# A change to a kernel

A Trainium2 kernel in raw Bass. Each change is traced through the code before it is run; then its result is given, and at the end why.

## The inputs

From the reference program:

~~~python
kernel_name = 'mk_xattn_ffn_d1_seqx_r4_39d8c2'
~~~

The reference program's inputs, by name, type and shape:

~~~text
x: float32 [8, 512, 256]
ctx_1024: float32 [8, 64, 256]
mask_BxS2_bf1: bool [8, 64]
L0_xattn_Wq: float32 [256, 1024]
L0_xattn_Wk: float32 [256, 1024]
L0_xattn_Wv: float32 [256, 1024]
L0_xattn_Wo: float32 [1024, 256]
L0_xattn_inv_temp: float32 [16]
L0_ffn_ln1_g: float32 [256]
L0_ffn_ln1_b: float32 [256]
L0_ffn_ln2_g: float32 [256]
L0_ffn_ln2_b: float32 [256]
L0_ffn_wq: float32 [256, 256]
L0_ffn_bq: float32 [256]
L0_ffn_wk: float32 [256, 256]
L0_ffn_bk: float32 [256]
L0_ffn_wv: float32 [256, 256]
L0_ffn_bv: float32 [256]
L0_ffn_wo: float32 [256, 256]
L0_ffn_bo: float32 [256]
L0_ffn_gate_w: float32 [256, 8]
L0_ffn_gate_b: float32 [8]
L0_ffn_w1: float32 [8, 256, 1024]
L0_ffn_b1: float32 [8, 1024]
L0_ffn_w2: float32 [8, 1024, 256]
L0_ffn_b2: float32 [8, 256]
~~~

## The kernel

This version passes the check below. Parts that the changes do not touch are left out, as marked.

~~~python
from contextlib import ExitStack
import concourse.bass as bass
from concourse import mybir
F32 = mybir.dt.float32
F32R = mybir.dt.float32r
I32 = mybir.dt.int32
U32 = mybir.dt.uint32
U8 = mybir.dt.uint8
ALU = mybir.AluOpType
ACT = mybir.ActivationFunctionType
AX = mybir.AxisListType
P = 128
B, S, DM = 8, 512, 256
KT = DM // P
H, CK = 16, 64
HP = H // 2
PAIRS = CK // 2
NH, D = 16, 16
NT = S // P
TILES = B * NT
TOK = B * S
E, FF = 8, 1024
# ... lines 23 to 25 left out
G = NH // 4
VC = 32
# ... lines 28 to 30 left out
COLS = {}
for _name, _n in (("temp", HP), ("ln1_g", KT), ("ln1_b", KT), ("bq", KT), ("bk", KT), ("bv", KT),
# ... lines 33 to 84 stand in the diff
        first = min((d for d in due if d[0] is not None), key=lambda d: d[0])
        first[0] = next(first[1], None)
NCONST = 12
VX_EARLY, VX, VF = 14, 37, 8
PX_EARLY, PX, PF = 3, 27, 8
W1COLS = KT * FF + FT
DCON = {}
for _name, _n in (("before", P), ("ones", P), ("order", E), ("steps", TILES), ("starts", ETILES + 1), ("tile", ETILES), ("row", P), ("part", 1),
                  ("token", TILES)):
# ... lines 94 to 97 left out
def at(i, per, count):
    return i * per + (count + 1)
def program(nc, x, ctxT, maskb, wqT, wk, wv, wo, cols, fwq, fwk, fwv, fwo, bo, gate_w, gate_b,
            w1b, w2t, b2, ident_in, dcon_in, out):
    ctx = ExitStack()
    with ctx:
# ... lines 104 to 117 left out
        parts_d = dram("parts_d", (4, NH * D, S))
# ... lines 119 to 125 left out
        gb_b = sb("gb_b", [P, E])
        wqT_s = sb("wqT_s", [P, HP, DM])
        wo_s = sb("wo_s", [P, HP, DM])
        fw = {n: sb("f" + n, [P, KT, DM]) for n in ("q", "k", "v", "o")}
        gw = sb("gw", [P, KT, E])
        logits = sb("logits", [P, TILES * E])
        zrow = sb("zrow", [NT * 4, P])
        def cv(name, n):
            return col[:, COLS[name][0] + n:COLS[name][0] + n + 1]
# ... lines 135 to 139 left out
        M = sa("M", [P, KT, H * CK])
        VW = sa("VW", [P, HP, DM])
# ... lines 142 to 145 left out
        xn = sa("xn", [P, NT, DM])
# ... lines 147 to 162 left out
        pT = sa("pT", [P, HP * P])
# ... lines 164 to 169 left out
        yn = sa("yn", [P, DM])
        hnT = sa("hnT", [P, KT, S])
        parts = sa("parts", [P, 2, 2, S], F32R)
        qs = sa("qs", [P, 4 * NSLOT, S], F32R)
        ks = sa("ks", [P, 4 * NSLOT, S], F32R)
        v32 = sa("v32", [P, NT, NH, VC])
        nmax = sa("nmax", [P, 2, 4 * NT])
        cT = sa("cT", [NT * 4, P], F32R)
        pt = sa("pt", [P, 2, 4, S])
# ... lines 179 to 181 left out
        oT = sa("oT", [P, KT, P])
# ... lines 183 to 187 left out
        xyf = sa("xyf", [P, 2, 2 * DM])
        row = sa("row", [P, 2, 2 * DM])
        znT = sa("znT", [P, KT, P])
# ... lines 191 to 196 left out
        fr = [bank(f"fr{n}") for n in range(NFR)]
# ... lines 198 to 208 left out
        xs_full, xt_full, fr_full, o_full = lsem("xs_full"), lsem("xt_full"), lsem("fr_full"), lsem("o_full")
        xs_emptied = [lsem(f"xs_emptied{n}") for n in range(2)]
        xt_emptied, o_emptied = lsem("xt_emptied"), lsem("o_emptied")
        fr_emptied = [lsem(f"fr_emptied{n}") for n in range(NFR)]
# ... lines 213 to 219 left out
        part_hi, parts_stored = lsem("part_hi"), [lsem(f"parts_stored{n}") for n in range(2)]
        stack_loaded = [lsem(f"stack_loaded{n}") for n in range(NSLOT)]
        xy_stored, xyf_loaded = [[lsem(f"{name}{n}") for n in range(2)] for name in ("xy_stored", "xyf_loaded")]
        c_loaded = lsem("c_loaded")
# ... lines 224 to 236 left out
        def xs_written(eng, i, u):
            eng.wait_ge(xs_full, at(i, len(XS), XS_N[u] + 1))
        def xs_read(eng, i, u):
            n = XS_N[u]
            eng.wait_ge(xs_emptied[n % 2], at(i, len(XS) // 2, n // 2 + 1))
        def xt_written(eng, i, u):
# ... lines 243 to 257 stand in the diff
                    eng.sem_inc(q, 1)
            @start.sync
            def _(sp):
# ... lines 261 to 270 left out
            @start.gpsimd
            def _(pool):
# ... lines 273 to 290 stand in the diff
                sp.dma_start(dst, src).then_inc(const_loaded, 16)
            sp.dma_start(pre_ctx, ctxT.rearrange("(k p) n -> p k n", p=P)).then_inc(proj_loaded, 16)
            sp.dma_start(pre_w[0], wk.rearrange("(k p) n -> p k n", p=P)).then_inc(proj_loaded, 16)
            sp.dma_start(pre_w[1], wv.rearrange("(k p) n -> p k n", p=P)).then_inc(proj_loaded, 16)
# ... lines 295 to 304 left out
            for n in range(2 * HP):
                sp.wait_ge(kv_copied[n % 2], n // 2 + 1)
                sp.dma_start((kT_d, vT_d)[n % 2][n // 2], pre_out[(n // 2) % 2][n % 2])\
                  .then_inc(kv_stored[n % 2][(n // 2) % 2], 16)
            for q in kv_stored[0] + kv_stored[1]:
                sp.wait_ge(q, 16 * HP // 2)
            sp.wait_ge(zeroed, 2)
            sp.dma_start(rows_d[TOK:TOK + 1, :].rearrange("o (a c) -> (o a) c", c=P), zrow[0:4, :])\
# ... lines 313 to 320 stand in the diff
                for dst, src in ((kbd, kT_d), (vbd, vT_d)):
                    for hh in range(2):
                        r = slice(CK * hh, CK * hh + CK)
                        sp.dma_start(dst[r, :, r],
                                     src[:, r, bass.ds(b * CK, CK)].rearrange("h p s -> p h s"))\
                          .then_inc(kbd_loaded, 16)
                yield RESID[3] + 1.5
                if not isinstance(b, int) or b > 0:
                    sp.wait_ge(xt_emptied, at(b, len(XT), XT_N["av", 3] + 1 - len(XT)))
# ... lines 330 to 369 stand in the diff
            def load_xy(i):
                for t in range(NT):
                    yield at_tail(max(t - 1, 0)) - 6.0 if t < 2 else at_tail(t - 2) + 4.4
                    for q in xy_stored:
                        sp.wait_ge(q, at(i, 32, 32))
                        hold()
                    sp.wait_ge(res_ready, at(i, NT, max(t - 1, 0)))
                    hold()
                    sp.dma_start(xyf[:, t % 2, :], xy_d[bass.ds(i * S + t * P, P), :]).then_inc(xyf_loaded[t % 2], 16)
            def store_rows(i):
                for t in range(NT):
                    yield at_tail(t) + 5.4
                    sp.wait_ge(res_ready, at(i, NT, t + 1))
                    hold()
# ... lines 384 to 393 stand in the diff
        @block.tensor
        def _(pe):
            def mm(o, l, r, first=True, last=True):
                return pe.matmul(o, l, r, start=first, stop=last)
# ... lines 398 to 412 left out
            def xs_slot(i, u):
                n = XS_N[u]
                pe.wait_ge(xs_emptied[n % 2], at(i, len(XS) // 2, n // 2))
                return xs[n % 2]
            def xt_slot(i, u):
# ... lines 418 to 429 stand in the diff
                    mt, half = c // 2, c % 2
                    for j in range(4):
                        hp = 4 * half + j
# ... lines 433 to 439 stand in the diff
                        ins = mm(o[:, j * DM:(j + 1) * DM], vbd[:, hp, :], wo_s[:, hp, :])
                    ins.then_inc(xs_full, 1)
            def x_scores(i, t):
                yield SCORE[t]
                pe.wait_ge(xn_ready, at(i, NT, t + 1))
                o = xt_slot(i, ("xn", t))
                for k in range(KT):
                    ins = tr(o[:, k * P:(k + 1) * P], xn[:, t, k * P:(k + 1) * P])
                ins.then_inc(xt_full, 1)
                for half in range(2):
                    yield SCORE[t] + 1.0 + 1.8 * half
                    if half == 0:
                        xt_read(pe, i, ("xn", t))
                    o = xs_slot(i, ("sc", t, half))
                    if t == 0 and half == 0:
                        xs_read(pe, i, ("M", 3))
                    for k in range(KT):
                        ins = mm(o[:, :], xnT[:, k, :], M[:, k, half * 512:(half + 1) * 512], k == 0, k == KT - 1)
                    ins.then_inc(xs_full, 1)
            def x_pT(i, t):
                for half in range(2):
                    yield PT[t] + 0.9 * half
                    if half == 0:
                        pe.wait_ge(p_ready, at(i, NT, t + 1))
                    o = xs_slot(i, ("pT", t, half))
                    for j in range(4):
                        h0 = 8 * half + 2 * j
                        ins = tr(o[:, j * P:(j + 1) * P], m[:, h0:h0 + 2, :].rearrange("p h c -> p (h c)"))
                    ins.then_inc(xs_full, 1)
                yield PT[t] + 2.2
                o = xt_slot(i, ("av", t))
                xs_read(pe, i, ("pT", t, 1))
                for hp in range(HP):
                    ins = mm(o[:, 0:DM], pT[:, hp * P:(hp + 1) * P], VW[:, hp, :], hp == 0, hp == HP - 1)
                ins.then_inc(xt_full, 1)
            def y_turn(i, t):
                yield YTURN[t]
                pe.wait_ge(yn_ready, at(i, NT, t + 1))
                o = xt_slot(i, ("yn", t))
                for k in range(KT):
# ... lines 480 to 510 stand in the diff
                    ins.then_inc(fr_full, 1)
            def first_pass(i, g):
# ... lines 513 to 524 stand in the diff
                tr(o[0:4 * NT, 0:P], nmax[:, g % 2, :]).then_inc(fr_full, 1)
            def second_pass(i, g):
# ... lines 527 to 533 stand in the diff
                    mm(o[:, :], ks[:, sl, t * P:(t + 1) * P], qs[:, sl, :]).then_inc(fr_full, 1)
            def pv(i, g):
                for t in range(NT):
                    yield at_pv(g, t)
                    fr_read(pe, i, ("st", g, 4 * t + 3))
                    if t == 0:
                        pe.wait_ge(o_emptied, at(i, G, g))
# ... lines 541 to 564 left out
            def gate(i, t):
# ... lines 566 to 570 left out
                ins.then_inc(fr_full, 1)
                yield FR_AT["gate", t]
                o = fr_slot(i, ("gate", t))
                fr_read(pe, i, ("zT", t))
# ... lines 575 to 584 stand in the diff
                if bias is None:
                    return act.activation(o, src, ACT.Copy, scale=scale)
                return act.activation(o, src, ACT.Identity, scale=scale, bias=bias)
# ... lines 588 to 593 left out
                   .then_inc(kv_copied[0], 1)
            act.wait_ge(consts_ready, 2)
# ... lines 596 to 614 stand in the diff
                yield SCORE[t] + 0.5
                xt_written(act, i, ("xn", t))
                copy(xnT[:, :, :].rearrange("p k c -> p (k c)"), xt[:, 0:DM]).then_inc(xt_emptied, 1)
                for half in range(2):
                    u = ("sc", t, half)
                    yield SCORE[t] + 1.9 + 1.8 * half
                    xs_written(act, i, u)
                    if t > 0 and half == 0:
                        act.wait_ge(s_ready, at(i, NT, t))
                    copy(sraw[:, half * 512:(half + 1) * 512], xs[XS_N[u] % 2][:, :])\
                        .then_inc(xs_emptied[XS_N[u] % 2], 1)
            def negate(i, t):
# ... lines 627 to 633 left out
            def exponent(i, t):
# ... lines 635 to 637 left out
                act.activation(ev, ev, ACT.Exp).then_inc(e_ready, 1)
            def pT_out(i, t):
                for half in range(2):
                    u = ("pT", t, half)
                    yield PT[t] + 0.5 + 0.9 * half
                    xs_written(act, i, u)
# ... lines 644 to 650 stand in the diff
                copy(xy[:, t % 2, DM:2 * DM], x1, r[:, 0:1], r[:, 2:3]).then_inc(y_ready, 1)
                if t > 0:
                    xt_written(act, i, ("yn", t - 1))
                copy(yn[:, :], x1, r[:, 1:2], r[:, 3:4]).then_inc(yn_ready, 1)
            def y_out(b, t, i):
                yield YTURN[t] + 0.5
                if t == 0 and i is not None:
                    fr_written(act, i, ("v", NT - 1))
                xt_written(act, b, ("yn", t))
                for k in range(KT):
                    ins = copy(hnT[:, k, t * P:(t + 1) * P], xt[:, k * P:(k + 1) * P], cv("ln1_g", k), cv("ln1_b", k))
                ins.then_inc(xt_emptied, 1)
# ... lines 663 to 686 stand in the diff
                    u = ("st", g, n)
                    yield FR_AT[u] + 0.3
# ... lines 689 to 703 stand in the diff
                if g > 0:
                    fr_written(act, i, ("ot", g - 1))
                copy(osb[:, :], ob[:, :]).then_inc(o_emptied, 1)
            def tail_out(i, t):
                u = ("oT", t)
# ... lines 709 to 716 stand in the diff
                act.wait_ge(rows_stored[t % 2], at(i, 8 * NT, 16 * (t // 2)))
                copy(row[:, t % 2, 0:DM], z[:, t % 2, :], zr[:, t % 2, 0:1], zr[:, t % 2, 1:2]).then_inc(zn_ready, 1)
                u = ("zT", t)
# ... lines 720 to 731 stand in the diff
            def step(part, i, ins):
                signal, per = (vf_step, VF) if part == "f" else (vx_step, VX)
                steps[part] += 1
                ins.then_inc(signal, 1)
                dve.wait_ge(signal, at(i, per, steps[part]))
# ... lines 737 to 743 left out
            nc.vector.tensor_scalar(col[:, t0[0]:t0[0] + t0[1]], col[:, t0[0]:t0[0] + t0[1]], CK ** -0.5, None,
                                    ALU.mult).then_inc(consts_ready, 1)
            nc.vector.tensor_scalar(bias_m[:, :], mask_u[:, :], 1.0, MASKED, ALU.subtract, ALU.mult)\
              .then_inc(consts_ready, 1)
            for n in range(HP):
                dve.wait_ge(kv_full, 2 * n + 2)
                if n >= 2:
# ... lines 751 to 757 stand in the diff
                step("xe", i, ins)
                dve.wait_ge(xr_ready, at(i, NT, 0))
# ... lines 760 to 816 left out
            def residual(i, t, part):
# ... lines 818 to 821 left out
                nc.vector.tensor_tensor(xy[:, t % 2, 0:DM], xt[:, 0:DM], xb[:, t, :], ALU.add).then_inc(xt_emptied, 1)
                xt_read(dve, i, ("av", t))
                dve.wait_ge(yr_ready, at(i, NT, t))
                stats(part, i, xy[:, t % 2, 0:DM], ystat[:, :], ymv[:, :]).then_inc(ymv_ready, 1)
            def x_early(b):
# ... lines 827 to 860 stand in the diff
                fr_written(dve, i, u)
# ... lines 862 to 869 stand in the diff
            def gate(i, t):
# ... lines 871 to 883 stand in the diff
            gp = nc.gpsimd
            gp.memset(qs[:, :, :].bitcast(F32), 0.0)
            gp.memset(ks[:, :, :].bitcast(F32), 0.0).then_inc(p_set, 1)
            gp.memset(mhalf[:, :], -0.5)
            gp.memset(v32[:, :, :, :], 0.0).then_inc(p_set, 1)
            pool.wait_ge(p_set, 2)
            gp.memset(ks[4 * D:4 * D + 1, :, :].bitcast(F32), 1.0).then_inc(p_set, 1)
            pool.wait_ge(p_set, 3)
            gp.memset(v32[:, :, :, D:D + 1], 1.0).then_inc(zeroed, 1)
# ... lines 893 to 895 left out
            def hold():
                pool.sem_inc(p_gate, 1)
            def step(part, i, ins):
                signal, per = (pf_step, PF) if part == "f" else (px_step, PX)
                steps[part] += 1
                ins.then_inc(signal, 1)
                pool.wait_ge(signal, at(i, per, steps[part]))
                hold()
            def inv_std(part, i, o, var, tmp):
# ... lines 905 to 911 stand in the diff
                step("xe", i, gp.tensor_tensor(yv[:, 0:NT], xmv[:, :, 0], xr[:, :, 0], ALU.mult))
                gp.tensor_scalar(xr[:, :, 1], yv[:, 0:NT], -1.0, None, ALU.mult).then_inc(xr_ready, NT)
# ... lines 914 to 930 left out
            def keep_top(i, t):
# ... lines 932 to 934 left out
                gp.tensor_tensor(m[:, :, :], m[:, :, :], e[:, :, :], ALU.mult).then_inc(em_ready, 1)
            def weights(i, t):
                yield DENOM[t] + 2.8
                pool.wait_ge(rden_ready, at(i, NT, t + 1))
# ... lines 939 to 945 stand in the diff
                hold()
                r = yr[:, t % 2, :]
                step("xl", i, inv_std("xl", i, r[:, 0:1], ymv[:, 1:2], yv[:, 0:1]))
                step("xl", i, gp.tensor_scalar(yv[:, 1:2], ymv[:, 1:2], r[:, 0:1], r[:, 0:1], ALU.mult, ALU.mult))
                step("xl", i, inv_std("xl", i, yv[:, 2:3], yv[:, 1:2], yv[:, 3:4]))
# ... lines 951 to 957 stand in the diff
            def x_early(b):
# ... lines 959 to 965 stand in the diff
                        + [part(b, t) for t in range(NT) for part in (y_factors, y_bias)])
# ... lines 967 to 975 left out
            def residual_row(i, t):
                yield FR_AT["wo", t] + 2.8
                fr_read(pool, i, ("wo", t))
                pool.wait_ge(rows_stored[t % 2], at(i, 8 * NT, 16 * (t // 2)))
# ... lines 980 to 989 stand in the diff
        dcon = sb("dcon", [P, NDCON])
# ... lines 991 to 998 left out
        base = sb("base", [P, E])
        slot = sb("slot", [P, TILES])
# ... lines 1001 to 1008 left out
        rows = sb("rows", [P, 2, 2 * DM])
# ... lines 1010 to 1015 left out
        ot = sb("ot", [P, 2, DM])
# ... lines 1017 to 1036 left out
        def _(dve):
            count = [0]
# ... lines 1039 to 1047 left out
            settle(v.tensor_tensor(ow[:, :, :], oh[:, :, :], dc("order").unsqueeze(1).to_broadcast((P, TILES, E)),
                                   ALU.mult))
# ... lines 1050 to 1099 left out
            settle(v.tensor_scalar(wix, wix, float(P), dc("part"), ALU.mult, ALU.add))
# ... lines 1101 to 1170 left out
        def _(act):
            def turned_to(j, q):
                act.wait_ge(turned[q], reads(j, 1, 1))
                for k in range(KT):
                    ins = act.activation(znT2[:, q, k, :], ET[q][:, k * P:(k + 1) * P], ACT.Identity,
                                         scale=cv("ln2_g", k), bias=cv("ln2_b", k))
# ... lines 1177 to 1268 left out
~~~

## The check

Each version is built for the chip and then run in the instruction-level simulator with its race detector on. The run must end, and the outputs must be finite and agree with the reference within bounds. A version can fail by a data race, a semaphore race, a deadlock, NaN or inf, wrong values, a read of memory that it has not written, or a refusal by the build. The simulator fills memory that was never written with NaN and refuses most reads of bytes that still belong to an earlier tile.

## Change 1, to the kernel above

~~~diff
--- before.py
+++ after.py
@@ -33,52 +33,69 @@
                   ("ln2_g", KT), ("ln2_b", KT)):
     COLS[_name] = sum(n for _, n in COLS.values()), _n
 NCOLS = sum(n for _, n in COLS.values())
-STEP = (1.3, 1.3, 1.3, 0.6)
-START = (34.0, 57.0, 80.0, 103.0)
+HEAD = (86.0, 88.0, 90.0, 92.0)
+FIRST = (98.0, 0.65)
+CT0 = 1.0
+VPROJ = 2.0
+START = (6.0, 30.0, 54.0, 78.0)
+STEP = (1.4, 1.4, 1.4, 0.6)
 LEAD = 3
-def at_proj(name, n):
-    return {"q": 1.8 * n, "k": 3.6 + 1.8 * n, "v": 7.2 + 0.9 * n}[name]
+TAIL = (91.0, 2.6)
+TAIL_IN = (1.2, 5.3, 6.6)
+FOLD = 79.0
+STATS = 81.0
+SCORE = (86.5, 90.5, 112.0, 16.0)
+SPLIT = (92.0, 107.5, 6.0, 32.0)
+PIECE = ((93.5, 1.0), (109.0, 0.75), (8.0, 1.8), (34.0, 2.1))
+SHIFT = (94.0, 112.0, 8.1, 36.0)
+MASK = (106.0, 2.1, 30.0, 60.0)
+DENOM = (109.5, 5.0, 34.0, 63.5)
+PT = (113.5, 9.0, 38.0, 68.0)
+RESID = (117.5, 13.0, 43.0, 73.0)
+YTURN = (8.2, 18.5, 47.0, 78.0)
+Y_STORE = (12.0, 24.0, 50.0, 80.0)
+LATE = 200.0
+X_LATE = (False, False, False, True)
+XS_AT = {("M", c): FOLD + 0.85 * c for c in range(4)} | {("VW", c): FOLD + 3.5 + 0.85 * c for c in range(4)}
+XT_AT = {}
+for _t in range(NT):
+    for _h in range(2):
+        XS_AT["sc", _t, _h] = SCORE[_t] + 1.0 + 1.8 * _h + LATE * (_t > 2)
+        XS_AT["pT", _t, _h] = PT[_t] + 0.9 * _h + LATE * (_t > 0)
+    XT_AT |= {("xn", _t): SCORE[_t] + LATE * (_t > 2), ("av", _t): PT[_t] + 2.2 + LATE * (_t > 0),
+              ("yn", _t): YTURN[_t] + LATE}
+XS, XT = sorted(XS_AT, key=XS_AT.get), sorted(XT_AT, key=XT_AT.get)
+XS_N = {u: n for n, u in enumerate(XS)}
+XT_N = {u: n for n, u in enumerate(XT)}
 def at_s(g, n):
-    return 19.0 + 0.65 * n if g == 0 else START[g - 1] + STEP[g - 1] * (n - LEAD) - 0.1
+    return FIRST[0] + FIRST[1] * n if g == 0 else START[g - 1] + STEP[g - 1] * (n - LEAD) - 0.1
 def at_st(g, n):
     return START[g] + STEP[g] * n
 def at_pv(g, t):
     return at_st(g, 4 * t + 3) + (1.5 * STEP[g] if t < NT - 1 else 0.9)
 def at_ct(g):
-    return 30.0 if g == 0 else at_st(g - 1, 15) + 0.3
+    return CT0 if g == 0 else at_st(g - 1, 15) + 0.3
 def at_ot(g):
     return at_pv(g, NT - 1) + 2.0
 def at_tail(t):
-    return 117.5 + 2.6 * t
-SPLIT = (99.5, 114.2, 1.8, 27.0)
-PIECE = ((101.0, 1.0), (118.0, 0.9), (3.5, 1.3), (30.0, 2.6))
-MASK = (113.0, 0.3, 20.5, 61.5)
-DENOM = (116.5, 5.0, 25.0, 66.0)
-SCORE = (94.0, 98.2, 119.0, 20.0)
-PT = (121.5, 10.3, 31.0, 72.0)
-YTURN = (9.3, 19.0, 42.0, 84.0)
-RESID = (127.5, 16.3, 38.0, 79.0)
-SHIFT = (101.2, 120.0, 9.0, 30.0)
-XS = [("M", c) for c in range(4)] + [("VW", c) for c in range(4)]
-XS += [("sc", t, h) for t in (0, 1, 2) for h in range(2)]
-XS += [("pT", 0, h) for h in range(2)] + [("pT", 1, h) for h in range(2)] + [("sc", 3, h) for h in range(2)]
-XS += [("pT", t, h) for t in (2, 3) for h in range(2)]
-XT = [("xn", 0), ("xn", 1), ("xn", 2), ("av", 0), ("yn", 0), ("av", 1), ("yn", 1), ("xn", 3),
-      ("av", 2), ("yn", 2), ("av", 3), ("yn", 3)]
-FR_AT = {(name, n): at_proj(name, n) for name, count in (("q", 2), ("k", 2), ("v", NT)) for n in range(count)}
+    return TAIL[0] + TAIL[1] * t
+FR_HEAD = {("q", 0): HEAD[0], ("k", 0): HEAD[1], ("q", 1): HEAD[2], ("k", 1): HEAD[3]}
+FR_HEAD |= {("s", 0, n): at_s(0, n) for n in range(16)}
+FR_BODY = {("v", t): VPROJ + 0.9 * t for t in range(NT)}
 for _g in range(G):
-    FR_AT |= {("s", _g, n): at_s(_g, n) for n in range(16)} | {("st", _g, n): at_st(_g, n) for n in range(16)}
-    FR_AT |= {("ct", _g): at_ct(_g), ("ot", _g): at_ot(_g)}
+    FR_BODY |= {("s", _g, n): at_s(_g, n) for n in range(16) if _g > 0} | {("st", _g, n): at_st(_g, n) for n in range(16)}
+    FR_BODY |= {("ct", _g): at_ct(_g), ("ot", _g): at_ot(_g)}
 for _t in range(NT):
-    FR_AT |= {("oT", _t): at_tail(_t), ("wo", _t): at_tail(_t) + 1.2, ("zT", _t): at_tail(_t) + 5.3,
-              ("gate", _t): at_tail(_t) + 6.6}
-FR = sorted(FR_AT, key=FR_AT.get)
-XS_N = {u: n for n, u in enumerate(XS)}
-XT_N = {u: n for n, u in enumerate(XT)}
-FR_N = {u: n for n, u in enumerate(FR)}
+    FR_BODY |= {("oT", _t): at_tail(_t), ("wo", _t): at_tail(_t) + TAIL_IN[0], ("zT", _t): at_tail(_t) + TAIL_IN[1],
+                ("gate", _t): at_tail(_t) + TAIL_IN[2]}
+FR_AT = FR_HEAD | FR_BODY
 NFR = 4
-assert len(XS) % 2 == 0 and len(FR) % NFR == 0
+FR_N, FR_HEAD_N, FR_BODY_N = [{u: n for n, u in enumerate(sorted(places, key=places.get))}
+                              for places in (FR_AT, FR_HEAD, FR_BODY)]
+assert len(XS) % 2 == 0 and len(FR_AT) % NFR == 0 and len(FR_HEAD) % NFR == 0
+STACK = 16 * 9
 NSLOT = 3
+SLOT = (0, 1, 2, 1)
 def weave(*streams):
     due = [[next(s, None), s] for s in streams]
     while any(place is not None for place, _ in due):
@@ -243,15 +260,19 @@
             eng.wait_ge(xt_full, at(i, len(XT), XT_N[u] + 1))
         def xt_read(eng, i, u):
             eng.wait_ge(xt_emptied, at(i, len(XT), XT_N[u] + 1))
+        def fr_place(i, u):
+            if u in FR_HEAD:
+                return FR_HEAD_N[u] if isinstance(i, int) and i == 0 else len(FR_HEAD) - len(FR_AT) + FR_N[u]
+            return len(FR_HEAD) + (FR_BODY_N if isinstance(i, int) and i == B - 1 else FR_N)[u]
         def fr_written(eng, i, u):
-            eng.wait_ge(fr_full, at(i, len(FR), FR_N[u] + 1))
+            eng.wait_ge(fr_full, at(i, len(FR_AT), fr_place(i, u) + 1))
         def fr_read(eng, i, u):
-            n = FR_N[u]
-            eng.wait_ge(fr_emptied[n % NFR], at(i, len(FR) // NFR, n // NFR + 1))
-        def fr_bank(u):
-            return fr[FR_N[u] % NFR]
-        def fr_sem(u):
-            return fr_emptied[FR_N[u] % NFR]
+            n = fr_place(i, u)
+            eng.wait_ge(fr_emptied[n % NFR], at(i, len(FR_AT) // NFR, n // NFR + 1))
+        def fr_bank(i, u):
+            return fr[fr_place(i, u) % NFR]
+        def fr_sem(i, u):
+            return fr_emptied[fr_place(i, u) % NFR]
         with nc.Block() as start:
             def raise_to_one(eng, share):
                 for q in started[share::5]:
@@ -273,18 +294,15 @@
                 raise_to_one(pool, 4)
         block_ctx = ExitStack()
         block = block_ctx.enter_context(nc.Block())
-        def iterations(eng, F, x_early, x_late):
-            def run(f=None, late=None, early=None):
-                streams = []
-                for part in (f and F(*f), late and x_late(*late), early and x_early(*early)):
-                    streams += part if isinstance(part, (list, tuple)) else [part] if part else []
-                weave(*streams)
-            run(early=(0,))
-            run(late=(0,), early=(1,))
+        def iterations(eng, body, head, x_early, x_late):
+            def run(*parts):
+                weave(*(stream for part in parts for stream in part))
+            run(x_early(0))
+            run(x_late(0), head(0), x_early(1))
             with eng.Fori(0, B - 2) as i:
-                run(f=(i,), late=(i + 1, i), early=(i + 2,))
-            run(f=(B - 2,), late=(B - 1, B - 2))
-            run(f=(B - 1,))
+                run(body(i), head(i + 1, i), x_late(i + 1, i), x_early(i + 2))
+            run(body(B - 2), head(B - 1, B - 2), x_late(B - 1, B - 2))
+            run(body(B - 1))
         @block.sync
         def _(sp):
             def cload(dst, src):
@@ -313,8 +331,8 @@
               .then_inc(scratch_set, 16)
             def hold():
                 sp.sem_inc(sp_gate, 1)
-            def x_early(b):
-                yield 70.0
+            def x_loads(b):
+                yield FOLD - 14.0
                 if not isinstance(b, int) or b > 0:
                     sp.wait_ge(xs_full, at(b, len(XS), XS_N["VW", 3] + 1 - len(XS)))
                     hold()
@@ -330,40 +348,45 @@
                     hold()
                 sp.dma_start(xb[:, :, :], x[bass.ds(b, 1)].rearrange("a (t p) d -> p (a t) d", p=P))\
                   .then_inc(x_loaded, 16)
-            def x_late(b, i=None):
+            def y_stores(b):
                 for t in range(NT):
-                    yield (5.0, 22.0, 44.0, 86.0)[t]
+                    yield Y_STORE[t]
                     sp.wait_ge(yb_ready, at(b, NT, t + 1))
                     hold()
                     sp.dma_start(xy_d[bass.ds(b * S + t * P, P), :], xy[:, t % 2, :]).then_inc(xy_stored[t % 2], 16)
             def store_parts(i):
-                for n, u in enumerate((("q", 0), ("q", 1), ("k", 0), ("k", 1))):
+                for n, u in enumerate((("q", 0), ("k", 0), ("q", 1), ("k", 1))):
                     yield FR_AT[u] + 2.8
-                    base, mt = 2 * (n // 2), n % 2
+                    base, mt = 2 * (u[0] == "k"), u[1]
+                    if n == 0:
+                        sp.wait_ge(stack_loaded[SLOT[3]], at(i, 2 * STACK, 0))
+                        hold()
                     fr_read(sp, i, u)
-                    for j in range(2):
-                        sp.dma_start(parts_d[base + j, mt * P:(mt + 1) * P, :],
-                                     parts[:, n % 2, j, :].bitcast(F32)).then_inc(parts_stored[n % 2], 16)
-                for q in parts_stored:
-                    sp.wait_ge(q, at(i, 64, 64))
                     hold()
-            def load_stack(i, g, place):
-                slot = g % NSLOT
+                    sp.dma_start(parts_d[base:base + 2, mt * P:(mt + 1) * P, :].rearrange("j p s -> p j s"),
+                                 parts[:, n % 2, :, :].bitcast(F32)).then_inc(parts_stored[n % 2], 16)
+            def load_stack(i, g, place, after=None):
+                slot = SLOT[g]
                 sl = slice(4 * slot, 4 * slot + 4)
                 yield place
-                if g >= NSLOT:
-                    fr_written(sp, i, ("st", g - NSLOT, 15))
-                for dst, order in ((qs, (0, 0, 1, 1)), (ks, (2, 3, 2, 3))):
-                    for r, part in enumerate(order):
-                        src = parts_d[part, 64 * g:64 * g + 64, :].rearrange("(h d) s -> d h s", d=D)
-                        sp.dma_start(dst[D * r:D * r + D, sl, :].bitcast(F32), src)\
-                          .then_inc(stack_loaded[slot], 16)
+                if after is not None:
+                    fr_written(sp, *after)
+                    hold()
+                for q in parts_stored:
+                    sp.wait_ge(q, at(i, 32, 16 + 16 * (g // 2)))
+                    hold()
+                def rows(part):
+                    return parts_d[part, 64 * g:64 * g + 64, :].rearrange("(h d) s -> d h s", d=D)
+                for r, part in enumerate((0, 0, 1, 1)):
+                    sp.dma_start(qs[D * r:D * r + D, sl, :].bitcast(F32), rows(part)).then_inc(stack_loaded[slot], 16)
+                for r, part in enumerate((2, 3, 2, 3)):
+                    sp.dma_start(ks[D * r:D * r + D, sl, :].bitcast(F32), rows(part)).then_inc(stack_loaded[slot], 16)
                 sp.dma_start(qs[4 * D:4 * D + 1, sl, :].bitcast(F32).rearrange("o h (t c) -> o (h t) c", c=P),
                              zrow[:, :]).then_inc(stack_loaded[slot], 16)
             def load_max(i):
                 for g in range(G):
                     yield at_ct(g) + 0.6
-                    sl = slice(4 * (g % NSLOT), 4 * (g % NSLOT) + 4)
+                    sl = slice(4 * SLOT[g], 4 * SLOT[g] + 4)
                     fr_read(sp, i, ("ct", g))
                     sp.dma_start(qs[4 * D:4 * D + 1, sl, :].bitcast(F32).rearrange("o h (t c) -> o (h t) c", c=P),
                                  cT[:, :].bitcast(F32)).then_inc(c_loaded, 16)
@@ -384,10 +407,18 @@
                     sp.wait_ge(zn_ready, at(i, NT, t + 1))
                     hold()
                     sp.dma_start(rows_d[bass.ds(i * S + t * P, P), :], row[:, t % 2, :]).then_inc(rows_stored[t % 2], 16)
-            def F(i):
-                return (store_parts(i), load_stack(i, 0, 9.5), load_stack(i, 1, 13.0), load_stack(i, 2, 17.0),
-                        load_stack(i, 3, at_st(0, 15) + 1.0), load_max(i), load_xy(i), store_rows(i))
-            iterations(sp, F, x_early, x_late)
+            def head(i, last=None):
+                def after(g):
+                    return (last, ("st", g, 15)) if last is not None else None
+                return (store_parts(i), load_stack(i, 0, HEAD[1] + 5.0, after(0)), load_stack(i, 1, HEAD[3] + 4.0, after(3)),
+                        load_stack(i, 2, HEAD[3] + 8.0, after(2)))
+            def body(i):
+                return load_stack(i, 3, at_st(1, 15) + 1.0, (i, ("st", 1, 15))), load_max(i), load_xy(i), store_rows(i)
+            def x_early(b):
+                return [x_loads(b)]
+            def x_late(b, last=None):
+                return [y_stores(b)]
+            iterations(sp, body, head, x_early, x_late)
             for q in rows_stored:
                 sp.wait_ge(q, 16 * TILES // 2 + 1)
             sp.wait_ge(scratch_set, 16)
@@ -418,12 +449,12 @@
                 pe.wait_ge(xt_emptied, at(i, len(XT), XT_N[u]))
                 return xt
             def fr_slot(i, u):
-                n = FR_N[u]
-                pe.wait_ge(fr_emptied[n % NFR], at(i, len(FR) // NFR, n // NFR))
+                n = fr_place(i, u)
+                pe.wait_ge(fr_emptied[n % NFR], at(i, len(FR_AT) // NFR, n // NFR))
                 return fr[n % NFR]
             def fold(i):
                 for c in range(4):
-                    yield 87.0 + 0.85 * c
+                    yield XS_AT["M", c]
                     if c == 0:
                         pe.wait_ge(kbd_loaded, at(i, 64, 64))
                     o = xs_slot(i, ("M", c))
@@ -433,7 +464,7 @@
                         ins = mm(o[:, j * P:(j + 1) * P], wqT_s[:, hp, mt * P:(mt + 1) * P], kbd[:, hp, :])
                     ins.then_inc(xs_full, 1)
                 for c in range(4):
-                    yield 90.5 + 0.85 * c
+                    yield XS_AT["VW", c]
                     o = xs_slot(i, ("VW", c))
                     for j in range(2):
                         hp = 2 * c + j
@@ -480,31 +511,21 @@
                     ins = tr(o[:, k * P:(k + 1) * P], yn[:, k * P:(k + 1) * P])
                 ins.then_inc(xt_full, 1)
             def x_early(b):
-                yield from fold(b)
-                yield from x_scores(b, 0)
-                yield from x_scores(b, 1)
-                yield from x_scores(b, 2)
-                yield from x_pT(b, 0)
-            def x_late(b, i=None):
-                yield from y_turn(b, 0)
-                yield from x_pT(b, 1)
-                yield from y_turn(b, 1)
-                yield from x_scores(b, 3)
-                for t in (2, 3):
-                    yield from x_pT(b, t)
-                    yield from y_turn(b, t)
+                return [fold(b), x_pT(b, 0)] + [x_scores(b, t) for t in range(3)]
+            def x_late(b, last=None):
+                return [x_scores(b, 3)] + [x_pT(b, t) for t in (1, 2, 3)] + [y_turn(b, t) for t in range(NT)]
             def projections(i):
-                for name in ("q", "k"):
-                    for mt in range(2):
-                        yield at_proj(name, mt)
-                        if name == "q" and mt == 0:
-                            xt_read(pe, i, ("yn", NT - 1))
-                        o = fr_slot(i, (name, mt))
-                        for k in range(KT):
-                            ins = mm(o[:, :], fw[name][:, k, mt * P:(mt + 1) * P], hnT[:, k, :], k == 0, k == KT - 1)
-                        ins.then_inc(fr_full, 1)
+                for n, (name, mt) in enumerate((("q", 0), ("k", 0), ("q", 1), ("k", 1))):
+                    yield FR_AT[name, mt]
+                    if n == 0:
+                        xt_read(pe, i, ("yn", NT - 1))
+                    o = fr_slot(i, (name, mt))
+                    for k in range(KT):
+                        ins = mm(o[:, :], fw[name][:, k, mt * P:(mt + 1) * P], hnT[:, k, :], k == 0, k == KT - 1)
+                    ins.then_inc(fr_full, 1)
+            def values(i):
                 for t in range(NT):
-                    yield at_proj("v", t)
+                    yield FR_AT["v", t]
                     o = fr_slot(i, ("v", t))
                     for k in range(KT):
                         ins = mm(o[:, 0:DM], hnT[:, k, t * P:(t + 1) * P], fw["v"][:, k, :], k == 0, k == KT - 1)
@@ -513,12 +534,12 @@
                 for n in range(16):
                     t, h = n // 4, n % 4
                     yield at_s(g, n)
-                    slot = g % NSLOT
+                    slot = SLOT[g]
                     if n == 0:
-                        per = 144 * len(range(slot, G, NSLOT))
-                        pe.wait_ge(stack_loaded[slot], at(i, per, 144 * (g // NSLOT + 1)))
+                        pe.wait_ge(stack_loaded[slot], at(i, STACK * SLOT.count(slot), STACK * (1 + SLOT[:g].count(slot))))
                     o = fr_slot(i, ("s", g, n))
                     mm(o[:, :], qs[:, 4 * slot + h, t * P:(t + 1) * P], ks[:, 4 * slot + h, :]).then_inc(fr_full, 1)
+            def turn_max(i, g):
                 yield at_ct(g)
                 fr_read(pe, i, ("s", g, 15))
                 o = fr_slot(i, ("ct", g))
@@ -527,7 +548,7 @@
                 for n in range(16):
                     t, h = n // 4, n % 4
                     yield at_st(g, n)
-                    sl = 4 * (g % NSLOT) + h
+                    sl = 4 * SLOT[g] + h
                     o = fr_slot(i, ("st", g, n))
                     if n == 0:
                         pe.wait_ge(c_loaded, at(i, 16 * G, 16 * (g + 1)))
@@ -575,10 +596,13 @@
                 for k in range(KT):
                     ins = mm(o[:, 0:E], znT[:, k, :], gw[:, k, :], k == 0, k == KT - 1)
                 ins.then_inc(fr_full, 1)
-            def F(i):
-                return ([projections(i)] + [part(i, g) for g in range(G) for part in (first_pass, second_pass, pv)]
+            def head(i, last=None):
+                return projections(i), first_pass(i, 0)
+            def body(i):
+                return ([values(i)] + [first_pass(i, g) for g in range(1, G)]
+                        + [part(i, g) for g in range(G) for part in (turn_max, second_pass, pv)]
                         + [part(i, t) for t in range(NT) for part in (out_proj, gate)])
-            iterations(pe, F, x_early, x_late)
+            iterations(pe, body, head, x_early, x_late)
         @block.scalar
         def _(act):
             def copy(o, src, scale=1.0, bias=None):
@@ -596,19 +620,19 @@
             def fold_out(i):
                 for c in range(4):
                     u = ("M", c)
-                    yield 87.6 + 0.85 * c
+                    yield XS_AT["M", c] + 0.6
                     xs_written(act, i, u)
                     copy(M[:, c // 2, (c % 2) * 512:(c % 2 + 1) * 512], xs[XS_N[u] % 2][:, :])\
                         .then_inc(xs_emptied[XS_N[u] % 2], 1)
                 for c in range(4):
                     u = ("VW", c)
-                    yield 91.1 + 0.85 * c
+                    yield XS_AT["VW", c] + 0.6
                     xs_written(act, i, u)
                     copy(VW[:, 2 * c:2 * c + 2, :].rearrange("p h d -> p (h d)"), xs[XS_N[u] % 2][:, :])\
                         .then_inc(xs_emptied[XS_N[u] % 2], 1)
             def x_norm(i):
                 for t in range(NT):
-                    yield 92.0 + 0.01 * t if t < 2 else 97.0 + t
+                    yield SCORE[0] - 1.0 + 0.01 * t if t < 2 else SCORE[1] + t
                     act.wait_ge(xr_ready, at(i, NT, t + 1))
                     copy(xn[:, t, :], xb[:, t, :], xr[:, t, 0:1], xr[:, t, 1:2]).then_inc(xn_ready, 1)
             def scores_out(i, t):
@@ -644,7 +668,7 @@
                     copy(pT[:, half * 512:(half + 1) * 512], xs[XS_N[u] % 2][:, :])\
                         .then_inc(xs_emptied[XS_N[u] % 2], 1)
             def y_norm(i, t):
-                yield RESID[t] + 3.0 if t > 0 else 2.0
+                yield RESID[t] + 3.0 if t > 0 else 0.8
                 act.wait_ge(yr_ready, at(i, NT, t + 1))
                 r = yr[:, t % 2, :]
                 x1 = xy[:, t % 2, 0:DM]
@@ -663,24 +687,26 @@
             def x_early(b):
                 return [fold_out(b), x_norm(b), scores_out(b, 0), scores_out(b, 1), scores_out(b, 2), negate(b, 0),
                         exponent(b, 0), negate(b, 1), exponent(b, 1), pT_out(b, 0)]
-            def x_late(b, i=None):
+            def x_late(b, last=None):
                 return ([part(b, t) for t in (2, 3) for part in (negate, exponent)]
-                        + [part(b, t) for t in (1, 2, 3) for part in (pT_out,)] + [scores_out(b, 3)]
-                        + [y_norm(b, t) for t in range(NT)] + [y_out(b, t, i) for t in range(NT)])
+                        + [pT_out(b, t) for t in (1, 2, 3)] + [scores_out(b, 3)]
+                        + [y_norm(b, t) for t in range(NT)] + [y_out(b, t, last) for t in range(NT)])
             def heads_out(i):
-                for n, u in enumerate((("q", 0), ("q", 1), ("k", 0), ("k", 1))):
+                for n, u in enumerate((("q", 0), ("k", 0), ("q", 1), ("k", 1))):
                     yield FR_AT[u] + 1.7
                     fr_written(act, i, u)
-                    if n >= 2:
-                        act.wait_ge(parts_stored[n % 2], at(i, 64, 32))
-                    copy(parts[:, n % 2, 0, :], fr_bank(u)[:, :], 1.0, cv("b" + u[0], n % 2))\
+                    act.wait_ge(parts_stored[n % 2], at(i, 32, 16 * (n // 2)))
+                    copy(parts[:, n % 2, 0, :], fr_bank(i, u)[:, :], 1.0, cv("b" + u[0], u[1]))\
                         .then_inc(part_hi, 1)
+            def values_out(i):
                 for t in range(NT):
                     u = ("v", t)
                     yield FR_AT[u] + 0.9
+                    if t == 0:
+                        act.wait_ge(o_full, at(i, G * NT, 0))
                     fr_written(act, i, u)
-                    copy(v32[:, t, :, 0:D], fr_bank(u)[:, 0:DM].rearrange("p (h d) -> p h d", d=D))\
-                        .then_inc(fr_sem(u), 1)
+                    copy(v32[:, t, :, 0:D], fr_bank(i, u)[:, 0:DM].rearrange("p (h d) -> p h d", d=D))\
+                        .then_inc(fr_sem(i, u), 1)
             def exps(i, g):
                 for n in range(16):
                     t, h = n // 4, n % 4
@@ -689,15 +715,14 @@
                     if h == 0:
                         act.wait_ge(o_full, at(i, G * NT, max(g * NT + t - 1, 0)))
                     fr_written(act, i, u)
-                    act.activation(pt[:, t % 2, h, :], fr_bank(u)[:, :], ACT.Exp, scale=D ** -0.5)\
-                       .then_inc(fr_sem(u), 1)
+                    act.activation(pt[:, t % 2, h, :], fr_bank(i, u)[:, :], ACT.Exp, scale=D ** -0.5)\
+                       .then_inc(fr_sem(i, u), 1)
             def max_out(i, g):
                 u = ("ct", g)
                 yield at_ct(g) + 0.2
                 fr_written(act, i, u)
-                if g > 0:
-                    act.wait_ge(c_loaded, at(i, 16 * G, 16 * g))
-                copy(cT[:, :], fr_bank(u)[0:4 * NT, 0:P]).then_inc(fr_sem(u), 1)
+                act.wait_ge(c_loaded, at(i, 16 * G, 16 * g))
+                copy(cT[:, :], fr_bank(i, u)[0:4 * NT, 0:P]).then_inc(fr_sem(i, u), 1)
             def o_out(i, g):
                 yield at_pv(g, NT - 1) + 0.9
                 act.wait_ge(o_full, at(i, G * NT, NT * (g + 1)))
@@ -709,8 +734,8 @@
                 yield FR_AT[u] + 0.4
                 fr_written(act, i, u)
                 for k in range(KT):
-                    ins = copy(oT[:, k, :], fr_bank(u)[:, k * P:(k + 1) * P], 1.0, cv("bv", k))
-                ins.then_inc(fr_sem(u), 1)
+                    ins = copy(oT[:, k, :], fr_bank(i, u)[:, k * P:(k + 1) * P], 1.0, cv("bv", k))
+                ins.then_inc(fr_sem(i, u), 1)
             def z_norm(i, t):
                 yield at_tail(t) + 4.3
                 act.wait_ge(zr_ready, at(i, NT, t + 1))
@@ -720,12 +745,14 @@
                 yield FR_AT[u] + 0.4
                 fr_written(act, i, u)
                 for k in range(KT):
-                    ins = copy(znT[:, k, :], fr_bank(u)[:, k * P:(k + 1) * P], cv("ln2_g", k), cv("ln2_b", k))
-                ins.then_inc(fr_sem(u), 1)
-            def F(i):
-                return ([heads_out(i)] + [part(i, g) for g in range(G) for part in (exps, max_out, o_out)]
+                    ins = copy(znT[:, k, :], fr_bank(i, u)[:, k * P:(k + 1) * P], cv("ln2_g", k), cv("ln2_b", k))
+                ins.then_inc(fr_sem(i, u), 1)
+            def body(i):
+                return ([values_out(i)] + [part(i, g) for g in range(G) for part in (exps, max_out, o_out)]
                         + [part(i, t) for t in range(NT) for part in (tail_out, z_norm)])
-            iterations(act, F, x_early, x_late)
+            def head(i, last=None):
+                return [heads_out(i)]
+            iterations(act, body, head, x_early, x_late)
         @block.vector
         def _(dve):
             steps = {"xe": 0, "xl": VX_EARLY, "f": 0}
@@ -751,7 +778,7 @@
                     dve.wait_ge(kv_stored[1][n % 2], 16 * (n // 2))
                 nc.vector.tensor_copy(pre_out[n % 2][1], fr[(2 * n + 1) % NFR][:, :]).then_inc(kv_copied[1], 1)
             def x_stats(i):
-                yield 88.0
+                yield STATS
                 dve.wait_ge(x_loaded, at(i, 16, 16))
                 for t in range(NT):
                     ins = nc.vector.bn_stats(xstat[:, t, :], xb[:, t, :])
@@ -827,34 +854,34 @@
                 steps["xe"] = 0
                 return [x_stats(b), split(b, 0, "xe"), threshold(b, 0, "xe"), mask(b, 0, "xe"),
                         denominators(b, 0, "xe"), split(b, 1, "xe"), threshold(b, 1, "xe"), residual(b, 0, "xe")]
-            def x_late(b, i=None):
+            def x_late(b, last=None):
                 steps["xl"] = VX_EARLY
                 return ([mask(b, 1, "xl"), denominators(b, 1, "xl"), residual(b, 1, "xl")]
                         + [part(b, t, "xl") for t in (2, 3) for part in (split, threshold, mask, denominators, residual)])
             def low_parts(i):
-                for n, u in enumerate((("q", 0), ("q", 1), ("k", 0), ("k", 1))):
+                for n, u in enumerate((("q", 0), ("k", 0), ("q", 1), ("k", 1))):
                     yield FR_AT[u] + 2.2
                     dve.wait_ge(part_hi, at(i, 4, n + 1))
-                    nc.vector.scalar_tensor_tensor(parts[:, n % 2, 1, :], fr_bank(u)[:, :], cv("b" + u[0], n % 2),
+                    nc.vector.scalar_tensor_tensor(parts[:, n % 2, 1, :], fr_bank(i, u)[:, :], cv("b" + u[0], u[1]),
                                                    parts[:, n % 2, 0, :].bitcast(F32), ALU.add, ALU.subtract)\
-                      .then_inc(fr_sem(u), 1)
+                      .then_inc(fr_sem(i, u), 1)
             def maxima(i, g):
                 for n in range(16):
                     t, h = n // 4, n % 4
                     u = ("s", g, n)
                     yield FR_AT[u] + 0.6
                     fr_written(dve, i, u)
-                    nc.vector.tensor_reduce(nmax[:, g % 2, 4 * h + t:4 * h + t + 1], fr_bank(u)[:, :], AX.X, ALU.max,
-                                            negate=True).then_inc(fr_sem(u), 1)
+                    nc.vector.tensor_reduce(nmax[:, g % 2, 4 * h + t:4 * h + t + 1], fr_bank(i, u)[:, :], AX.X, ALU.max,
+                                            negate=True).then_inc(fr_sem(i, u), 1)
             def normalise(i, g):
                 u = ("ot", g)
                 yield FR_AT[u] + 0.6
                 fr_written(dve, i, u)
-                o = fr_bank(u)[:, :].rearrange("p (t h c) -> p t h c", t=NT, c=VC)
+                o = fr_bank(i, u)[:, :].rearrange("p (t h c) -> p t h c", t=NT, c=VC)
                 step("f", i, nc.vector.reciprocal(rz[:, :, :], o[:, :, :, D]))
                 nc.vector.tensor_tensor(on[:, :, 4 * D * g:4 * D * (g + 1)].rearrange("p t (h d) -> p t h d", d=D),
                                         o[:, :, :, 0:D], rz[:, :, :].unsqueeze(3).to_broadcast((P, NT, 4, D)),
-                                        ALU.mult).then_inc(fr_sem(u), 1)
+                                        ALU.mult).then_inc(fr_sem(i, u), 1)
             def z_rows(i, t):
                 u = ("wo", t)
                 yield FR_AT[u] + 1.0
@@ -862,8 +889,8 @@
                 dve.wait_ge(xyf_loaded[t % 2], at(i, 32, 16 * (t // 2) + 16))
                 if t > 1:
                     dve.wait_ge(res_ready, at(i, NT, t - 1))
-                nc.vector.tensor_tensor(z[:, t % 2, :], fr_bank(u)[:, 0:DM], xyf[:, t % 2, DM:2 * DM], ALU.add)\
-                  .then_inc(fr_sem(u), 1)
+                nc.vector.tensor_tensor(z[:, t % 2, :], fr_bank(i, u)[:, 0:DM], xyf[:, t % 2, DM:2 * DM], ALU.add)\
+                  .then_inc(fr_sem(i, u), 1)
                 fr_read(dve, i, u)
                 dve.wait_ge(zr_ready, at(i, NT, t))
                 stats("f", i, z[:, t % 2, :], zstat[:, :], zmv[:, :]).then_inc(zmv_ready, 1)
@@ -871,13 +898,15 @@
                 u = ("gate", t)
                 yield FR_AT[u] + 0.6
                 fr_written(dve, i, u)
-                nc.vector.tensor_tensor(logits[:, bass.ds(i * (NT * E) + t * E, E)], fr_bank(u)[:, 0:E], gb_b[:, :],
-                                        ALU.add).then_inc(fr_sem(u), 1)
-            def F(i):
+                nc.vector.tensor_tensor(logits[:, bass.ds(i * (NT * E) + t * E, E)], fr_bank(i, u)[:, 0:E], gb_b[:, :],
+                                        ALU.add).then_inc(fr_sem(i, u), 1)
+            def body(i):
                 steps["f"] = 0
-                return ([low_parts(i)] + [part(i, g) for g in range(G) for part in (maxima, normalise)]
+                return ([maxima(i, g) for g in range(1, G)] + [normalise(i, g) for g in range(G)]
                         + [part(i, t) for t in range(NT) for part in (z_rows, gate)])
-            iterations(dve, F, x_early, x_late)
+            def head(i, last=None):
+                return low_parts(i), maxima(i, 0)
+            iterations(dve, body, head, x_early, x_late)
             assert steps == {"xe": VX_EARLY, "xl": VX, "f": VF}, steps
         @block.gpsimd
         def _(pool):
@@ -905,7 +934,7 @@
                 step(part, i, gp.tensor_scalar(tmp, var, EPS, None, ALU.add))
                 return gp.tensor_tensor(o, tmp, mhalf[:, 0:tmp.shape[1]], ALU.pow)
             def x_factors(i):
-                yield 88.5
+                yield STATS + 0.8
                 pool.wait_ge(xmv_ready, at(i, 1, 1))
                 hold()
                 step("xe", i, inv_std("xe", i, xr[:, :, 0], xmv[:, :, 1], yv[:, 0:NT]))
@@ -939,7 +968,7 @@
                 gp.tensor_tensor(m[:, :, :], m[:, :, :], rden[:, t % 2, :].unsqueeze(2).to_broadcast((P, H, CK)),
                                  ALU.mult).then_inc(p_ready, 1)
             def y_factors(i, t):
-                yield RESID[t] + 1.0 if t > 0 else 0.1
+                yield RESID[t] + 1.0 if t > 0 else -1.0
                 pool.wait_ge(ymv_ready, at(i, NT, t + 1))
                 if t > 1:
                     pool.wait_ge(yn_ready, at(i, NT, t - 1))
@@ -951,7 +980,7 @@
                 step("xl", i, gp.tensor_tensor(r[:, 1:2], r[:, 0:1], yv[:, 2:3], ALU.mult))
                 gp.tensor_scalar(r[:, 2:4], r[:, 0:2], ymv[:, 0:1], -1.0, ALU.mult, ALU.mult).then_inc(yr_ready, 1)
             def y_bias(i, t):
-                yield RESID[t] + 3.5 if t > 0 else 2.7
+                yield RESID[t] + 3.5 if t > 0 else 1.5
                 pool.wait_ge(y_ready, at(i, NT, t + 1))
                 yb = xy[:, t % 2, DM:2 * DM]
                 gp.tensor_tensor(yb, yb, bo_b[:, :], ALU.add).then_inc(yb_ready, 1)
@@ -959,7 +988,7 @@
                 steps["xe"] = 0
                 return [x_factors(b), add_bias(b, 0), add_bias(b, 1), add_bias(b, 2), shift(b, 0), shift(b, 1),
                         keep_top(b, 0), weights(b, 0)]
-            def x_late(b, i=None):
+            def x_late(b, last=None):
                 steps["xl"] = PX_EARLY
                 return ([shift(b, 2), shift(b, 3), add_bias(b, 3)]
                         + [part(b, t) for t in (1, 2, 3) for part in (keep_top, weights)]
@@ -980,10 +1009,12 @@
                 pool.wait_ge(xyf_loaded[t % 2], at(i, 32, 16 * (t // 2) + 16))
                 gp.tensor_tensor(row[:, t % 2, DM:2 * DM], xyf[:, t % 2, 0:DM], z[:, t % 2, :], ALU.add)\
                   .then_inc(res_ready, 1)
-            def F(i):
+            def body(i):
                 steps["f"] = 0
                 return [part(i, t) for t in range(NT) for part in (z_factors, residual_row)]
-            iterations(pool, F, x_early, x_late)
+            def head(i, last=None):
+                return []
+            iterations(pool, body, head, x_early, x_late)
             assert steps == {"xe": PX_EARLY, "xl": PX, "f": PF}, steps
         attn_space.close()
         block_ctx.close()
~~~

### Trace

1. Hunks in order:
 - Schedule tables: new places. XS and XT are sorted from them. FR is split into FR_HEAD (20 units) and FR_BODY. `SLOT = (0, 1, 2, 1)`, `STACK = 144`.
 - `fr_place`: the place of a unit in the banks `fr[0..3]`, and in `fr_full` and `fr_emptied`.
 - `iterations`: head(i+1) runs beside body(i).
 - Sync: loads and y stores; `store_parts` with one DMA per unit into `parts_d`; `load_stack` waits; `load_max` slots.
 - Tensor: projections, values, first_pass and turn_max become separate streams, and x parts become parallel streams.
 - Scalar: order q0,k0,q1,k1; waits on `parts_stored`, `o_full`, `c_loaded`.
 - Vector and gpsimd: the same split, new places.

2. Counts. FR_HEAD has 4+16 = 20. FR_BODY has v 4, s 48, st 64, ct 4, ot 4, tail 16 = 140. The total is 160, so 40 uses per bank, and all three are multiples of 4. XS has 16 units and XT has 12.

3. `fr_place`. Head(0) uses FR_HEAD_N, 0..19. Run(body i, head i+1) should start at 20+160i. Body gives 160i+20+FR_N. Head(i+1) gives 160(i+1)+20-160+FR_N, the same base. Body(7) uses 20+FR_BODY_N. In the loop, trip i=0 refers back to `("s",0,15)` with a symbolic i: -140+FR_N. Its place 107.75 is the latest of all (gate 3 is 105.4), so FR_N=159 and the result is 19, equal to FR_HEAD_N. No other head unit is named from a printed body part. Negative places floor correctly, and the 160 per iteration is a multiple of 4.

4. Does PE emit in the order of FR_N? The numbers: ct0 1.0; s1 from 1.7 by 1.4; v 2, 2.9, 3.8, 4.7; st0 6..27; ct1 27.3. Near the end: st3 78..87 with q0 86 between, k0 88, ot3 89.9, q1 90, oT0 91, k1 92, wo0 92.2. Later wo3 is 100.0 between s 99.95 and gate1 100.2. One collision exists: `at_ot(0)` = 27+0.9+2 = 29.9 and `at_s(2,3)` = 30-0.1 = 29.9. Likewise ot1 and s(3,3) are both 53.9.

5. At such a tie the sort keeps insertion order, so ot0 has place m and s(2,3) has m+1. `weave` takes the first stream in the list, and first_pass(2) stands before pv(0). If the unprinted yield of ot is `at_ot(g)`, PE emits s(2,3) first. Then the wait of ot for m+1 would be met by s(2,3)'s increment. Does anything read bank m too early? On DVE both places are 29.9+0.6, and the list puts maxima first. `maxima(2,3)` waits for place m+1, that is both increments, and only afterwards does `normalise(0)` run. Matmuls complete in program order by the Trainium skill's tensor engine page, so both results have landed.

6. The other user is `o_out(g)` with `fr_written(act, i, ("ot", g - 1))`. It first waits for `o_full` of NT*(g+1), incremented by matmuls emitted after ot(g-1), so the read of osb is over. Bank semaphores are per bank; the swap of adjacent units leaves each bank's own sequence intact. Can the swap block? Maxima waits for ot0, ot0 waits for ACT's copy of ob at 28.8, which waits for pv at 27.9; no link leads back to s(2,3). The tie is harmless.

7. `parts_stored[n % 2]`: two DMAs, 32 per iteration. q0 and q1 use semaphore 0, k0 and k1 semaphore 1. SP order: 88.8, 90.8, 92.8 (q1), load 0 at 93.0, 94.8 (k1), load 1 at 96, load 2 at 100. Load 0 waits 32i+17 with the q1 DMA possibly in flight. Could q1's partial increments fill q0's count? ACT writes q1's part only after `parts_stored[0]` reaches 32i+17, and SP issues q1 only after `fr_read`, which follows DVE, which follows that ACT write. So q0 was complete. k1 before load 1 is ordered likewise. Groups 0,1 need rows 0..127, groups 2,3 need 128..255 and wait 32i+33.

8. The new DMA: `parts_d[base:base+2, ...]` as p j s against `parts[:, n % 2, :, :]`, both 128×2×512. Partition is dim 0 on SBUF. j=0 high, j=1 low; bases 0 and 2 match the orders (0,0,1,1) and (2,3,2,3).

9. `stack_loaded`: slot 1 counts 288 per iteration; g=1 waits 288i+145, g=3 288i+289. Slots 0 and 2 count 144. Load 3 waits for st(1,15), by which PE has waited for load 1's count, so the two do not mix. Head loads wait for st(0,15), st(3,15), st(2,15) of the last body: each is the last reader of its slot. The row written by `load_max` was complete before those st units by `c_loaded`.

10. Overwriting `parts_d` in head(i+1): `stack_loaded[1]` at 288(i+1)+1 covers g=3. For slots 0 and 2, PE waited for their counts before s(0,0) and s(2,0), then issued q0, whose drain SP waits for. Ordered.

11. hnT: y_out of batch i+1 starts at 8.7 and waits `fr_written(act, i, ("v", NT - 1))`; v3 is at 4.7. q and k wait for yn3 (78). v32: the new `o_full` wait at 16i+1 covers the earlier pv readers. pv's read of v32 follows ACT's exps at 6.3, after values at 5.6. nmax slot 0: ct0 at 1.0 precedes maxima(2) at 26.3; slot 1: ct1 27.3 precedes maxima(3) at 50.3. The next head's maxima(0) at 98.6 follows ct2.

12. xs order: sc2h0 113, pT0h0 113.5, pT0h1 114.4, sc2h1 114.8; ACT drains 113.9, 114.0, 114.9, 115.7, the same order. Late pT1 9, sc3 17, pT2 38, pT3 68 match with LATE. XT late: yn0 8.2, av1 11.2, xn3 16, yn1 18.5, av2 40.2, yn2 47, av3 70.2, yn3 78: matches. M at 79 follows.

13. Step counters: xl ends on DVE with residual(3) at 73 and on pool at 74; xe starts at 81 and 81.8. Counts 14..37 and 3..27 stay consecutive.

14. SP deadlock check: load_xy at 85, 85, 95.4, 98; row stores 96.4, 99.0, 101.6, 104.2. They need residual rows at 95.0, 97.6 and so on, and z_norm at 95.3, each placed earlier. Load 0 at 93 precedes s(0,0) at 98. On pool, shift(1) at 112.0 (if placed by SHIFT) now precedes weights(0) at 112.3, and shift(3) 36.0 precedes weights(2) 36.8. The body of shift is left out; weights touches m and rden in the printed lines, so no cycle is seen.

15. The riskiest accesses are normalise's read of ot after the tie, closed by maxima being first on DVE and waiting for both, and the parts_stored count, closed by ACT's `16 * (n // 2)` wait. No failure follows from the printed lines; the remaining doubt lies in places left out. The forecast is that the version passes.

Verdict before the run: it passes the check (chance of passing: 72 in 100).

### Result

The version deadlocked.

~~~text
DeadlockException: Deadlock detected!
simulate(): machine quiescent with 15 timeline(s) still parked — deadlock:
  Core 0: PE waits for SP, SP waits for ACT, ACT waits for PE.
  The program has branches, so an instruction said to be still to come may never run.
  Core 0: PE is stuck at I-1487 (EventSemaphore, just before kernel.py:428): stack_l
~~~

## Trying a fix

The message, cut at `stack_l`, stops PE before a matmul, waiting for a stack load. By the places this is s(3,0): `at_s(3, 0)` = 54 - 4.2 - 0.1 = 49.7. `SLOT = (0, 1, 2, 1)` makes it wait for load 3 in slot 1. SP places that load at 52.0, behind `fr_written` of st(1,15), which PE emits only at 51.0. Before it, SP meets `load_max(2)` at 51.9, which needs ACT's copy of ct2; PE emits ct2 at 51.3. So PE, SP and ACT form the ring. The repair needs a slot whose last reader precedes 49.7: slot 0, free after st(0,15) at 27.0. The next head's load 0 must then follow st(3,15), and its load 1 st(1,15). This keeps the new timetable.

~~~diff
--- before.py
+++ after.py
@@ -96,5 +96,5 @@
 STACK = 16 * 9
 NSLOT = 3
-SLOT = (0, 1, 2, 1)
+SLOT = (0, 1, 2, 0)
 def weave(*streams):
     due = [[next(s, None), s] for s in streams]
@@ -411,8 +411,8 @@
                 def after(g):
                     return (last, ("st", g, 15)) if last is not None else None
-                return (store_parts(i), load_stack(i, 0, HEAD[1] + 5.0, after(0)), load_stack(i, 1, HEAD[3] + 4.0, after(3)),
+                return (store_parts(i), load_stack(i, 0, HEAD[1] + 5.0, after(3)), load_stack(i, 1, HEAD[3] + 4.0, after(1)),
                         load_stack(i, 2, HEAD[3] + 8.0, after(2)))
             def body(i):
-                return load_stack(i, 3, at_st(1, 15) + 1.0, (i, ("st", 1, 15))), load_max(i), load_xy(i), store_rows(i)
+                return load_stack(i, 3, at_st(0, 15) + 1.0, (i, ("st", 0, 15))), load_max(i), load_xy(i), store_rows(i)
             def x_early(b):
                 return [x_loads(b)]
~~~

Load 3 now stands at 28.0, behind st(0,15) at 27.0 and `load_max(1)` at 27.9, and ahead of s(3,0) at 49.7, so the ring is open. The next load 0 at 93.0 follows st(3,15) at 87.0. Counts follow `SLOT`: slot 0 takes 288 per iteration, slot 1 144, and `store_parts` waits on `SLOT[3]`, now slot 0. A second fault hidden in left-out lines is the main risk; the version should pass. Chance of passing: 80 in 100.

The patched version passed the check.

The run confirms that the ring is gone and that the outputs agree; the patched version was not run on a chip. The patch cures the fault: the load's release is emitted before the first matmul that waits for the load. The move of load 3 from 52.0 to 28.0 is part of the cure: at 52.0 SP would still meet `load_max(2)` first, and PE emits the ct2 that it needs only after s(3,0). The head's loads keep their places, but load 0 now waits for st(3,15) instead of st(0,15), and load 1 for st(1,15) instead of st(3,15). The edits were run only together. The try's "The repair needs a slot" is too strong: another place to mend would be the start of `first_pass(3)`, moved behind both st(1,15) at 51.0 and ct2 at 51.3, since `load_max(2)` stands before load 3 on SP (not run).

## Why change 1 failed

The rule comes from the code: each engine's `weave` emits its streams by place, and a wait blocks everything emitted after it on that engine. Before the change, `g % NSLOT` gave group 3 slot 0, whose last reader st(0,15) stood at 53.5, well ahead of s(3,0) at 76.0. The waits are unsatisfiable on a chip too; the Trainium skill's page on debugging hangs lists such a set as a cause of hangs (not run).

The trace in hindsight. Step 9 listed the counts "g=3 288i+289" and the load's wait on st(1,15), but asked only whether increments could mix. It never set the place of s(3,0) beside that of st(1,15). Step 14, the deadlock check, compared "Load 0 at 93 precedes s(0,0) at 98" and left load 3 and `load_max(2)` out.

Step 11 had already used maxima(3) at 50.3, which puts s(3,0) at 49.7, so the printed formulas show the crossing.

The tie of ot(0) with s(2,3) in steps 4 to 6 also stands in the patched version, which passed. Step 15's "No failure follows from the printed lines" is false. Step 2's "XS has 16 units" is false too: M and VW give 8, the scores 8 and pT 8, so 24; the count is still even, and the deadlock does not turn on it.

To carry over. When a change of slot map or of places touches a load that waits for a slot's last reader, compare on the consumer's in-order queue the place of that reader with the first wait for the load. The reader must be emitted first, for every reused slot and not only the first group. The same holds for whatever the loading queue waits for ahead of the load, here the ct2 of `load_max(2)`.
